# Rescheduling of the weight-block staging slots and their waits for the first pair, with a further small GpSimd operation around the cross-partition maximum

A Trainium2 kernel in raw Bass, reviewed for correctness before it was run.

## The reference

~~~python
import numpy as np
import jax
import jax.numpy as jnp
def _softmax(x, axis=-1):
    return jax.nn.softmax(x, axis=axis)
def _gelu(x):
    return jax.nn.gelu(x, approximate=True)
def _silu(x):
    return jax.nn.silu(x)
def _sigmoid(x):
    return jax.nn.sigmoid(x)
def _layernorm(x, axis=-1, eps=1e-05):
    m = jnp.mean(x, axis=axis, keepdims=True)
    v = jnp.var(x, axis=axis, keepdims=True)
    return (x - m) / jnp.sqrt(v + eps)
def _scatter_add(tgt, idx, src, axis=0):
    return tgt.at[idx].add(src)
def _segment_sum(src, seg, n):
    return jax.ops.segment_sum(src, seg, n)
kernel_name = 'mk_flamingo_gated_d1_seqx_r2_16b317'
def setup_inputs(seed: int=0):
    np.random.seed(seed)
    _w = jnp.asarray
    def _rec_inputs():
        import jax
        import jax.numpy as jnp
        _rk = jax.random.key(seed)
        x = -0.0003929 + 0.9999 * jax.random.normal(jax.random.fold_in(_rk, 1), (16, 256, 1024), jnp.float32)
        _lenS = 256 - jax.random.randint(jax.random.fold_in(_rk, 7), (16,), 0, max(1, 256 // 4) + 1, jnp.int32)
        _lenS2 = 256 - jax.random.randint(jax.random.fold_in(_rk, 8), (16,), 0, max(1, 256 // 4) + 1, jnp.int32)
        _ctx_1024P = jax.random.normal(jax.random.fold_in(_rk, 11), (16, 16, 512), jnp.float32)
        _ctx_1024c = jax.random.dirichlet(jax.random.fold_in(_rk, 511), 0.3 * jnp.ones((16,), jnp.float32), (16, 256))
        _ctx_1024t = jnp.einsum('bsk,bkd->bsd', _ctx_1024c, _ctx_1024P)
        _ctx_1024t = _ctx_1024t * jax.lax.rsqrt(jnp.mean(jnp.square(_ctx_1024t)) + 1e-12) * 0.953939
        ctx_1024 = 4.13588e-05 + 0.999923 * (_ctx_1024t + 0.3 * jax.random.normal(jax.random.fold_in(_rk, 611), (16, 256, 512), jnp.float32))
        _validS = jnp.arange(256)[None, :] < _lenS[:, None]
        _validS2 = jnp.arange(256)[None, :] < _lenS2[:, None]
        _causal = jnp.tril(jnp.ones((256, 256), dtype=bool))
        mask_Bx1x2048_ff1 = jnp.where(jnp.ones((16, 1, 1024), dtype=bool), 1.0, 0.0).astype(jnp.float32)
        mask_Bx1x1024_ff1 = jnp.where(jnp.ones((16, 1, 512), dtype=bool), 1.0, 0.0).astype(jnp.float32)
        _g = jax.random.normal(jax.random.fold_in(_rk, 9001), (2, 1), jnp.float32)
        _g = jnp.sign(_g) * jnp.maximum(jnp.abs(_g), 1.0) + (_g == 0) * 1.0
        g_xattn = _g[0]
        g_ffn = _g[1]
        return (x, ctx_1024, mask_Bx1x2048_ff1, mask_Bx1x1024_ff1, g_xattn, g_ffn)
    x, ctx_1024, mask_Bx1x2048_ff1, mask_Bx1x1024_ff1, g_xattn, g_ffn = _rec_inputs()
    def _L0_xattn_setup():
        import jax, jax.numpy as jnp
        import numpy as np
        B, E, COND, TX, TY, H = (16, 256, 256, 1024, 512, 8)
        D = E // H
        SCALE = float(E // H ** 0.5)
        EPS = 1e-05
        def _ws(w):
            m = w.mean(axis=1, keepdims=True)
            v = w.var(axis=1, keepdims=True)
            return (w - m) * jax.lax.rsqrt(v + EPS)
        def _conv(x, w, b, mask):
            out = jnp.einsum('oc,bct->bot', _ws(w), x) + b[None, :, None]
            return out * mask
        key = jax.random.key(seed)
        ks = jax.random.split(key, 12)
        inp = {'x': jax.random.normal(ks[0], (B, E, TX), jnp.float32), 'y': jax.random.normal(ks[1], (B, COND, TY), jnp.float32), 'mask': jnp.ones((B, 1, TX), jnp.float32), 'mask_cond': jnp.ones((B, 1, TY), jnp.float32), 'wq': jax.random.normal(ks[2], (E, COND), jnp.float32) * 0.02, 'bq': jnp.zeros((E,), jnp.float32), 'wk': jax.random.normal(ks[3], (E, COND), jnp.float32) * 0.02, 'bk': jnp.zeros((E,), jnp.float32), 'wv': jax.random.normal(ks[4], (E, E), jnp.float32) * 0.02, 'bv': jnp.zeros((E,), jnp.float32), 'wo': jax.random.normal(ks[5], (E, E), jnp.float32) * 0.02, 'bo': jnp.zeros((E,), jnp.float32), 'gamma': jnp.ones((E,), jnp.float32), 'beta': jnp.zeros((E,), jnp.float32)}
        return inp
    _L0_xattn_all = _L0_xattn_setup()
    _L0_xattn_in = {k: v for k, v in _L0_xattn_all.items() if k in ('wq', 'bq', 'wk', 'bk', 'wv', 'bv', 'wo', 'bo', 'gamma', 'beta')}
    del _L0_xattn_all
    def _L0_ffn_setup():
        import jax, jax.numpy as jnp
        import numpy as np
        TOP_K = 2
        key = jax.random.key(seed)
        ks = jax.random.split(key, 5)
        B, S, D, INTER, E = (4, 1024, 1024, 1024, 8)
        x = jax.random.normal(ks[0], (B, S, D), dtype=jnp.float32)
        w1 = jax.random.normal(ks[1], (INTER, D), dtype=jnp.float32) * (1.0 / np.sqrt(D))
        w3 = jax.random.normal(ks[2], (INTER, INTER), dtype=jnp.float32) * (1.0 / np.sqrt(INTER))
        w2 = jax.random.normal(ks[3], (D, INTER), dtype=jnp.float32) * (1.0 / np.sqrt(INTER))
        wr = jax.random.normal(ks[4], (E, D), dtype=jnp.float32) * (1.0 / np.sqrt(D))
        return {'x': x, 'w1': w1, 'w3': w3, 'w2': w2, 'wr': wr}
    _L0_ffn_all = _L0_ffn_setup()
    _L0_ffn_in = {k: v for k, v in _L0_ffn_all.items() if k in ('w1', 'w3', 'w2', 'wr')}
    del _L0_ffn_all
    return {'x': x, 'ctx_1024': ctx_1024, 'mask_Bx1x2048_ff1': mask_Bx1x2048_ff1, 'mask_Bx1x1024_ff1': mask_Bx1x1024_ff1, 'g_xattn': g_xattn, 'g_ffn': g_ffn, 'L0_xattn_wq': _L0_xattn_in['wq'], 'L0_xattn_bq': _L0_xattn_in['bq'], 'L0_xattn_wk': _L0_xattn_in['wk'], 'L0_xattn_bk': _L0_xattn_in['bk'], 'L0_xattn_wv': _L0_xattn_in['wv'], 'L0_xattn_bv': _L0_xattn_in['bv'], 'L0_xattn_wo': _L0_xattn_in['wo'], 'L0_xattn_bo': _L0_xattn_in['bo'], 'L0_xattn_gamma': _L0_xattn_in['gamma'], 'L0_xattn_beta': _L0_xattn_in['beta'], 'L0_ffn_w1': _L0_ffn_in['w1'], 'L0_ffn_w3': _L0_ffn_in['w3'], 'L0_ffn_w2': _L0_ffn_in['w2'], 'L0_ffn_wr': _L0_ffn_in['wr']}
def reference(x, ctx_1024, mask_Bx1x2048_ff1, mask_Bx1x1024_ff1, g_xattn, g_ffn, L0_xattn_wq, L0_xattn_bq, L0_xattn_wk, L0_xattn_bk, L0_xattn_wv, L0_xattn_bv, L0_xattn_wo, L0_xattn_bo, L0_xattn_gamma, L0_xattn_beta, L0_ffn_w1, L0_ffn_w3, L0_ffn_w2, L0_ffn_wr):
    import jax
    import jax.numpy as jnp
    def _L0_xattn_ref(x, y, mask, mask_cond, wq, bq, wk, bk, wv, bv, wo, bo, gamma, beta):
        import jax, jax.numpy as jnp
        import numpy as np
        B, E, COND, TX, TY, H = (16, 256, 256, 1024, 512, 8)
        D = E // H
        SCALE = float(E // H ** 0.5)
        EPS = 1e-05
        def _ws(w):
            m = w.mean(axis=1, keepdims=True)
            v = w.var(axis=1, keepdims=True)
            return (w - m) * jax.lax.rsqrt(v + EPS)
        def _conv(x, w, b, mask):
            out = jnp.einsum('oc,bct->bot', _ws(w), x) + b[None, :, None]
            return out * mask
        q = _conv(y, wq, bq, mask_cond)
        k = _conv(y, wk, bk, mask_cond)
        v = _conv(x, wv, bv, mask)
        split = lambda t: t.reshape(t.shape[0], H, D, t.shape[-1])
        q, k, v = (split(q), split(k), split(v))
        scores = jax.nn.softmax(jnp.einsum('bhdt,bhet->bhde', q, k) / SCALE, axis=-1)
        out = jnp.einsum('bhde,bhet->bhdt', scores, v)
        out = out.reshape(out.shape[0], E, -1)
        out = _conv(out, wo, bo, mask) + x
        mu = out.mean(axis=1, keepdims=True)
        var = out.var(axis=1, keepdims=True)
        out = (out - mu) * jax.lax.rsqrt(var + EPS) * gamma[None, :, None] + beta[None, :, None]
        return out * mask
    def _L0_ffn_ref(x, w1, w3, w2, wr):
        import jax, jax.numpy as jnp
        import numpy as np
        TOP_K = 2
        B, S, D = x.shape
        xr = x.reshape(-1, D)
        route_probs = jax.nn.softmax(xr @ wr.T, axis=-1)
        routes_k, indices_k = jax.lax.top_k(route_probs, TOP_K)
        gates = routes_k / jnp.sum(routes_k, axis=-1, keepdims=True)
        h = jax.nn.silu(xr @ w1.T)
        h = jax.nn.silu(h @ w3.T)
        h = h @ w2.T
        out = jnp.zeros_like(xr)
        for k in range(TOP_K):
            out = out.at[indices_k[:, k]].add(gates[:, k:k + 1] * h)
        return out.reshape(B, S, D)
    x = x + jnp.tanh(g_xattn[0]) * _L0_xattn_ref(_layernorm(x, axis=-1), ctx_1024, mask_Bx1x2048_ff1, mask_Bx1x1024_ff1, L0_xattn_wq, L0_xattn_bq, L0_xattn_wk, L0_xattn_bk, L0_xattn_wv, L0_xattn_bv, L0_xattn_wo, L0_xattn_bo, L0_xattn_gamma, L0_xattn_beta)
    x = x + jnp.tanh(g_ffn[0]) * _L0_ffn_ref(_layernorm(x, axis=-1), L0_ffn_w1, L0_ffn_w3, L0_ffn_w2, L0_ffn_wr)
    return x
_drawn_inputs = setup_inputs
def setup_inputs(seed=0):
    import zlib
    import numpy as np
    out = dict(_drawn_inputs(seed))
    spreads = {'L0_xattn_bq': (0.0, 0.8),
     'L0_xattn_bk': (0.0, 0.8),
     'L0_xattn_bv': (0.0, 0.8),
     'L0_xattn_bo': (0.0, 0.8),
     'L0_xattn_gamma': (1.0, 0.2),
     'L0_xattn_beta': (0.0, 0.399)}
    factors = {}
    for name, (base, spread) in spreads.items():
        noise = np.random.default_rng([zlib.crc32(name.encode()), seed]).standard_normal(out[name].shape)
        drawn = base * np.exp(spread * noise) if base else spread * noise
        out[name] = jnp.asarray(drawn.astype(out[name].dtype))
    for name, factor in factors.items():
        out[name] = (out[name] * factor).astype(out[name].dtype)
    return out
~~~

## The kernel before

This version passed the check below.

Parts that the change does not touch are left out, as marked.

~~~python
from contextlib import ExitStack
import concourse.bass as bass
from concourse import mybir
ALU = mybir.AluOpType
ACT = mybir.ActivationFunctionType
AX = mybir.AxisListType
F32 = mybir.dt.float32
F16 = mybir.dt.float16
BF16 = mybir.dt.bfloat16
I32 = mybir.dt.int32
U32 = mybir.dt.uint32
RMAX = bass.bass_isa.ReduceOp.max
P = 128
NB = 16
S = 256
T = 1024
TC = 512
HD = 32
NE = 8
CH = S // P
TT = T // P
CT = TC // P
PAIRS = NB // 2
TOK = 2 * S
FT = T // P
KT = TOK // P
GROUPS = FT + 2 * KT
STAGES = 15
EPS = 1e-5
SCORE = 1.0 / float(S // 8 ** 0.5)
XS = 1024.0
WS = 1024.0
TS = 64.0
MS = 8.0
SMALL = 16 * 11
ROUTER = (4, 5, 6)
H1S = 2.0 ** -16
H2S = 2.0 ** -16
def build(nc, a, out):
    ctx = ExitStack()
    def sb(name, shape, dt=F32):
        return ctx.enter_context(nc.sbuf_tensor(name, shape, dt))
    def sem(name):
        return ctx.enter_context(nc.semaphore(name))
    def need(eng, s, count):
        if isinstance(count, int) and count <= 0:
            return
        eng.wait_ge(s, count)
    def w_slot(i):
        return ((3, 0), (4, 0), (0, 0), (1, 0), (2, 0), (4, 1), (0, 1), (1, 1),
                (2, 1), (0, 2), (1, 2), (2, 2), (0, 3), (2, 3), (0, 4), (2, 4))[i]
    def w_blocks(g):
        return {0: (6, 7), 1: (8, 9), 2: (10, 11, 12), 3: (13, 14), 4: (15,)}.get(g, ())
    def first_pair(j):
        return isinstance(j, int) and j == 0
    with ctx:
        w1b = sb("w1b", [P, FT, 2, T], F16)
        w3b = sb("w3b", [P, FT, 2, T], F16)
        w1_hi, w1_lo, w3_hi, w3_lo = w1b[:, :, 0], w1b[:, :, 1], w3b[:, :, 0], w3b[:, :, 1]
        w1f, w3f = (w[:, :, :, :].rearrange("p k a t -> p (k a t)").bitcast(F32) for w in (w1b, w3b))
        w1n = w1f.rearrange("p (k t) -> p k t", k=FT)
        w3n = w3f.rearrange("p (k f c) -> p k f c", k=FT, f=FT)
        w2t = w1f.rearrange("p (t n) -> p t n", t=FT)
        xt_hi = sb("xt_hi", [P, TT, TOK], F16)
        xt_lo = sb("xt_lo", [P, TT, TOK], F16)
        h1_hi = sb("h1_hi", [P, FT, TOK], F16)
        h1_lo = sb("h1_lo", [P, FT, TOK], F16)
        h2_hi = sb("h2_hi", [P, 3, TOK], F16)
        h2_lo = sb("h2_lo", [P, 3, TOK], F16)
        w_part = [[h[:, at].rearrange("p a n -> p (a n)")
                   for h, at in ((h2, slice(0, 2)), (h1, slice(4, 6)), (h1, slice(6, 8)), (h1, slice(0, 2)), (h1, slice(2, 4)))]
                  for h1, h2 in ((h1_hi, h2_hi), (h1_lo, h2_lo))]
        xbuf = sb("xbuf", [P, 2, 2, CH, T], F32)
        xa = [xbuf[:, 0, b] for b in range(2)]
        xs = [xbuf[:, 1, b] for b in range(2)]
        w2st = xbuf[:, :, :, :, :].rearrange("p a b c t -> p (a b c) t")
        x_hi = sb("x_hi", [P, 2, CH, T], F16)
        x_lo = sb("x_lo", [P, 2, CH, T], F16)
        mrow = sb("mrow", [P, 2, T])
        tok_hi = [x_hi[:, b] for b in range(2)]
        tok_lo = [mrow[:, b, :].bitcast(F16).rearrange("p (c t) -> p c t", c=CH) for b in range(2)]
        ya = [x_lo[:, b].rearrange("p c t -> p (c t)").bitcast(F32).rearrange("p (c t) -> p c t", c=CH)
              for b in range(2)]
        y_hi = [x_hi[:, b, 0, :].rearrange("p (c t) -> p c t", c=CH) for b in range(2)]
        y_lo = [x_hi[:, b, 1, :].rearrange("p (c t) -> p c t", c=CH) for b in range(2)]
        ub = sb("ub", [P, 2, 2048])
        qk = [ub[:, b, :].rearrange("p (t n) -> p t n", t=CT) for b in range(2)]
        u = [ub[:, b, :].rearrange("p (t n) -> p t n", t=TT) for b in range(2)]
        mtmp = sb("mtmp", [P, TC])
        act_t = sb("act_t", [P, 2, TOK])
        bv_b = act_t[:, 1, S:2 * S].rearrange("p (c n) -> p c n", c=CH)
        sblk = sb("sblk", [P, 2, CH, P])
        t1_hi = sb("t1_hi", [P, CH, S], F16)
        t1_lo = sb("t1_lo", [P, CH, S], F16)
        m_hi = sb("m_hi", [P, 2, CH, S], F16)
        m_lo = sb("m_lo", [P, 2, CH, S], F16)
        cb = sb("cb", [P, 2, S])
        bo_b = sb("bo_b", [P, S])
        qkb_b = sb("qkb_b", [P, 2 * S])
        wqk_hi = sb("wqk_hi", [P, CH, 2 * S], F16)
        wqk_lo = sb("wqk_lo", [P, CH, 2 * S], F16)
        wo_t = sb("wo_t", [P, CH, S])
        wv_hi = sb("wv_hi", [P, CH, S], F16)
        wv_lo = sb("wv_lo", [P, CH, S], F16)
        bv_hi = sb("bv_hi", [P, CH, P], F16)
        bv_lo = sb("bv_lo", [P, CH, P], F16)
        wr_t = sb("wr_t", [P, FT, 2 * NE], F16)
        acc = sb("acc", [P, FT, 2 * NE])
        ident = sb("ident", [P, P])
        mtab = sb("mtab", [P, PAIRS, 56])
        mcur = sb("mcur", [P, 56])
        m1c = mcur[:, 0:16].rearrange("p (b t) -> p b t", b=2)
        m2c = mcur[:, 16:32].rearrange("p (b t) -> p b t", b=2)
        m2s = mcur[:, 32:48].rearrange("p (b t) -> p b t", b=2)
        mcc = mcur[:, 48:56].rearrange("p (b t) -> p b t", b=2)
        minus = sb("minus", [P, 8])
        nhalf = sb("nhalf", [P, 8])
        bst = sb("bst", [P, 8, 6])
# ... lines 119 to 139 left out
        spare = sb("spare", [P, 1])
        pspare = sb("pspare", [P, 1])
        gd = sb("gd", [P, 4, KT])
        iot = sb("iot", [P, NE])
# ... lines 144 to 152 left out
        bank = [ctx.enter_context(nc.psum_tensor(f"bank{n}", [P, 512], F32)) for n in range(8)]
# ... lines 154 to 159 left out
        tok_in = [sem(f"tok_in{b}") for b in range(2)]
        w_turned = [sem(f"w_turned{n}") for n in range(5)]
        y_in = [sem(f"y_in{b}") for b in range(2)]
        names = """wqk_in wvo_in w1a_in w1b_in w3a_in w3b_in small_in
# ... lines 164 to 187 left out
        mats = [(wn[:, 2 * n:2 * n + 2, :], a[w].rearrange("(c p) n -> p c n", p=P))
                for n, w in enumerate(("wq", "wk", "wv", "wo"))]
        smalls = [(wrf, a["wr"]), (msk, a["mask"].rearrange("q o (t p) -> (q o t) p", p=P)),
                   (mskc, a["mask_cond"].rearrange("q o (t p) -> (q o t) p", p=P)),
# ... lines 192 to 201 left out
        def _(sp):
# ... lines 203 to 226 left out
            def turn(i):
                slot, used = w_slot(i)
                sp.wait_ge(sm["w_lo"], i + 1)
                for part, w in zip(w_part, (w1_hi, w1_lo) if i < FT else (w3_hi, w3_lo)):
                    sp.dma_start(w[:, i % FT, :].rearrange("c (f p) -> c f p", f=FT), part[slot], transpose=True)\
                        .then_inc(w_turned[slot], 16)
            def pair(j, last=False):
                if j == 1:
# ... lines 235 to 254 left out
                load_mask(0, b)
            for k in range(FT):
                sp.dma_start(w3n[:, k], a["w3"].rearrange("(f p) (k c) -> k p f c", p=P, c=P)[k])\
                    .then_inc(sm["w3" + "ab"[k // 4] + "_in"], 16)
            for b in range(2):
                load_y(1, b)
            for b in range(2):
                tokens(0, b)
                turn(b)
            store(0)
            for i in range(2, FT):
                turn(i)
            for b in range(2):
                load_mask(1, b)
            for j in range(1, PAIRS):
                pair(j, last=j == PAIRS - 1)
            for b in range(2):
                sp.wait_ge(out_done[b], 16 * PAIRS)
                sp.wait_ge(tok_in[b], 64 * PAIRS)
            sp.dma_start(w2st, a["w2"].rearrange("(f p) d -> p f d", p=P)).then_inc(sm["w2_in"], 16)
            sp.dma_start(wrs, out[0, 0:NE, :]).then_inc(sm["row_in"], 16)
            sp.wait_ge(sm["fin_ready"], 2)
            sp.dma_start(out[0, 0:NE, :], out8).then_inc(sm["fin_out"], 16)
            sp.wait_ge(sm["fin_out"], 16)
        @block.gpsimd
        def _(pool):
            pool.memset(ident[:, :], 0.0)
            pool.memset(nhalf[:, :], -0.5)
            pool.memset(minus[:, :], -1.0)
            pool.memset(sc[:, :, :], 0.0)
            pool.memset(ms[:, :, :], 0.0).then_inc(sm["sc_zero"], 1)
            pool.memset(sblk[:, :, :, :], 0.0)
            pool.memset(acc[:, :, :], 0.0).then_inc(sm["acc_ready"], 1)
            pool.memset(bv_b[:, :, :], 1.0)
            pool.iota(iot[:, :], pattern=[[1, NE]], base=0, channel_multiplier=0,
                      allow_small_or_imprecise_dtypes=True).then_inc(sm["s_zero"], 1)
            pool.wait_ge(sm["s_zero"], 1)
            pool.affine_select(out=ident[:, :], in_=ident[:, :], compare_op=ALU.not_equal, fill=1.0,
                               base=0, pattern=[[-1, P]], channel_multiplier=1).then_inc(sm["ident_set"], 1)
            def coefs(q, mvt, cot, n, eps, scale, what, used, mask=None):
                s_mv, s_var, s_rstd, s_coef = (sm[what + x] for x in ("_mv", "_var", "_rstd", "_coef"))
                pool.wait_ge(s_mv, q + 1)
                if used is not None:
                    need(pool, *used)
                pool.tensor_tensor(cot[:, 1, 0:n], mvt[:, 0:n, 0], minus[:, 0:n], ALU.mult)
                pool.tensor_scalar(cot[:, 0, 0:n], mvt[:, 0:n, 1], eps, scale ** -2, ALU.add, ALU.mult)\
                    .then_inc(s_var, 1)
                pool.wait_ge(s_var, q + 1)
                if mask is None:
                    pool.tensor_tensor(cot[:, 2, 0:n], cot[:, 0, 0:n], nhalf[:, 0:n], ALU.pow).then_inc(s_rstd, 1)
                else:
                    pool.tensor_tensor(cot[:, 4, 0:n], cot[:, 0, 0:n], nhalf[:, 0:n], ALU.pow)\
                        .then_inc(sm["cn_mask"], 1)
                    pool.wait_ge(sm["cn_mask"], q + 1)
                    pool.tensor_tensor(cot[:, 2, 0:n], cot[:, 4, 0:n], mask, ALU.mult).then_inc(s_rstd, 1)
                pool.wait_ge(s_rstd, q + 1)
                pool.tensor_tensor(cot[:, 3, 0:n], cot[:, 1, 0:n], cot[:, 2, 0:n], ALU.mult).then_inc(s_coef, 1)
            def y_largest(j):
                pool.wait_ge(sm["y_max"], 2 * j + 2)
                pool.tensor_tensor(pspare[:, :], minus[:, 0:1], minus[:, 0:1], ALU.mult)
                pool.partition_all_reduce(ms[:, 1, 0:2], ms[:, 0, 0:2], P, RMAX).then_inc(sm["y_all"], 1)
            def ln1(q, b):
                coefs(q, mv, co[:, b], CH, EPS, XS, "ln1", (sm["xs_ready"], q - 1))
            def x_low(q, b):
                pool.wait_ge(sm["xs_ready"], q + 1)
                for h in range(4):
                    n, at = h // 2, slice(TC * (h % 2), TC * (h % 2) + TC)
                    ins = pool.tensor_tensor(x_lo[:, b, n, at], xs[b][:, n, at], x_hi[:, b, n, at], ALU.subtract)
                ins.then_inc(sm["xlo_ready"], 1)
            def add_beta(j, b, c):
                q = 2 * j + b
                for n in (2 * c, 2 * c + 1):
                    h = slice(TC * (n % 2), TC * (n % 2) + TC)
                    if n == 0:
                        pool.wait_ge(mrow_in[b], 16 * (j + 1))
                        pool.wait_ge(sm["xs_ready"], q + 1)
                        pool.wait_ge(sm["gcol_set"], 1)
                        need(pool, sm["xpre_ready"], q)
                    else:
                        pool.wait_ge(sm["mtmp_step"], 7 * q + 2 * n)
                    pool.tensor_tensor(mtmp[:, :], mrow[:, b, h], gcol[:, 1, c:c + 1].broadcast_to([P, TC]), ALU.mult)\
                        .then_inc(sm["mtmp_step"], 1)
                    pool.wait_ge(sm["mtmp_step"], 7 * q + 2 * n + 1)
                    pool.tensor_tensor(xa[b][:, c, h], xa[b][:, c, h], mtmp[:, :], ALU.add)\
                        .then_inc(sm["mtmp_step" if n < 3 else "xpre_ready"], 1)
            def values(q, b):
                coefs(q, mvc, coc, TT, EPS * XS * XS, 1.0, "cn", (sm["v_ready"], TT * q), m1c[:, b, :])
            def second_norm(q):
                coefs(q, mv2, co2, CH, EPS, XS, "ln2", (sm["xs2_ready"], CH * q))
            def bias_part(q, b):
                pool.wait_ge(sm["sm_copy"], q + 1)
                pool.wait_ge(sm["bias_set"], 1)
                for h in range(4):
                    tt = slice(2 * h, 2 * h + 2)
                    ins = pool.tensor_tensor(u[b][:, tt, :], bo_b[:, :].unsqueeze(1).broadcast_to([P, 2, S]),
                                             m1c[:, b, tt].unsqueeze(2).broadcast_to([P, 2, S]), ALU.mult)
                ins.then_inc(sm["ub_part"], 1)
            def attention(j, s, jn=None):
                if s == 12 and jn is not None:
                    y_largest(jn)
                if s == 2:
                    pool.wait_ge(sm["s_ready"], 2 * j + 1)
                    ln1(2 * j, 0)
                    bias_part(2 * j, 0)
                    x_low(2 * j, 0)
                if s == 3:
                    ln1(2 * j + 1, 1)
                    pool.wait_ge(sm["s_ready"], 2 * j + 2)
                    bias_part(2 * j + 1, 1)
                    x_low(2 * j + 1, 1)
                if s == 6:
                    pool.wait_ge(sm["ub_ready"], 2 * j + 2)
                    add_beta(j, 0, 0)
                    add_beta(j, 0, 1)
                    add_beta(j, 1, 0)
                if s == 7:
                    values(2 * j, 0)
                    add_beta(j, 1, 1)
                if s == 8:
                    values(2 * j + 1, 1)
                if s in (9, 10):
                    second_norm(2 * j + s - 9)
            for n in range(2):
# ... lines 378 to 398 left out
        def _(pe):
# ... lines 400 to 462 left out
            def times_value(q, b, bks=att[2:4]):
                pe.wait_ge(sm["t1_evac"], q + 1)
                if isinstance(q, int) and q < 2:
                    pe.wait_ge(sm["wv_lo_set"], 1)
                    pe.wait_ge(sm["sm_copy"], q + 1)
# ... lines 468 to 470 left out
                for c in range(CH):
                    for g in range(CH):
                        for n, (left, right) in enumerate(parts):
                            mm = pe.matmul(bks[0][:, S * c:S * c + S], left[:, g, P * c:P * c + P], right[:, g, :],
                                           start=g == 0 and n == 0, stop=g == CH - 1 and n == 2)
                mm.then_inc(sm["mt_mm"], 1)
                if first_pair(q):
                    pe.wait_ge(sm["bv_lo_set"], 1)
                for g in range(CH):
                    for n, (left, right) in enumerate(((bv_hi, t1_hi), (bv_hi, t1_lo), (bv_lo, t1_hi))):
                        mm = pe.matmul(bks[1][:, 0:S], left[:, g, :], right[:, g, :],
                                       start=g == 0 and n == 0, stop=g == CH - 1 and n == 2)
                mm.then_inc(sm["cb_mm"], 1)
            def long_product(q, b, t):
# ... lines 485 to 488 left out
                    need(pe, sm["u_ready"], TT * q + t - 3)
                elif t >= 2:
                    pe.wait_ge(sm[("mt_lo", "cb_evac")[t - 2]], 1 if first_pair(q) else q + 2)
                bk = att[t % 4]
                for c in range(CH):
                    pe.transpose(bk[:, P * c:P * c + P], xs[b][:, c, P * t:P * t + P], ident[:, :])
                n = 0
                for c in range(CH):
                    for left, right in ((x_hi, m_hi), (x_hi, m_lo), (x_lo, m_hi)):
                        mm = pe.matmul(bk[:, S:2 * S], left[:, b, c, P * t:P * t + P], right[:, b, c, :],
                                       start=n == 0, stop=n == 5)
                        n += 1
                mm.then_inc(sm["e_mm"], 1)
            def attention_back(q, b, n):
                pe.wait_ge(sm["v_ready"], TT * q + 4 * (n % 2) + 4)
                if b == 1:
                    need(pe, sm["x2_ready"], 4 * q + n - 3)
                else:
                    need(pe, sm["u_ready"], TT * (q + 1) + 5 + n)
                for r in range(4):
                    mm = pe.transpose(att[n][:, P * r:P * r + P],
                                      u[b][:, 4 * (n % 2) + r, P * (n // 2):P * (n // 2) + P], ident[:, :])
                mm.then_inc(sm["f_mm"], 1)
            def attention(j, s, d):
                b = s % 2
                if s == 0 and d in (4, 5, 6, 7):
                    project(2 * j, 0, (4, 5, 6, 7).index(d))
                elif s == 2 and d in (3, 4, 6, 7):
                    project(2 * j + 1, 1, (3, 4, 6, 7).index(d))
                elif s in (1, 3) and d == 2:
                    scores(2 * j + s // 2, s // 2)
                elif s in (3, 4) and d == 4:
                    out_times_scores(2 * j + s - 3, s - 3)
                elif (s, d) in ((4, 0), (5, 2)):
                    times_value(2 * j + s - 4, s - 4)
                elif s in (7, 8):
                    b = s - 7
                    long_product(2 * j + b, b, d)
                elif s in (9, 10) and d % 2 == 0:
                    attention_back(2 * j + s - 9, s - 9, d // 2)
            def ffn(j, g, d):
                if g == GROUPS:
                    j, g = j + 1, 0
                bk = fbk[g % 2]
                if d == 0 and g == 0:
                    need(pe, sm["z_used"], GROUPS * j - 1)
                if d == 0 and g >= 1:
                    need(pe, sm["z_used"], GROUPS * j + g - 1)
                if g < FT:
                    if g == 0 and d == 0:
                        for b in range(2):
                            pe.wait_ge(tok_in[b], 64 * (j + 1))
                    if d == 0 and first_pair(j):
                        slot, used = w_slot(g)
                        pe.wait_ge(w_turned[slot], 32 * (used + 1))
                    f = slice(P * d, P * d + P)
                    parts = ((w1_hi[:, g, f], xt_hi[:, d, :]), (w1_hi[:, g, f], xt_lo[:, d, :]),
                             (w1_lo[:, g, f], xt_hi[:, d, :]))
                else:
                    if g == FT:
                        pe.wait_ge(sm["h_lo"], GROUPS * j + d + 1)
                    if g == FT and d == 0 and first_pair(j):
                        for slot, n in enumerate((5, 3, 5)):
                            pe.wait_ge(w_turned[slot], 32 * n)
                    k, f = (g - FT) // 2, slice(TOK * (g % 2), TOK * (g % 2) + TOK)
                    tok = slice(P * k, P * k + P)
                    parts = ((h1_hi[:, d, tok], w3_hi[:, d, f]), (h1_hi[:, d, tok], w3_lo[:, d, f]),
                             (h1_lo[:, d, tok], w3_hi[:, d, f]))
                for n, (left, right) in enumerate(parts):
                    mm = pe.matmul(bk[:, :], left, right, start=d == 0 and n == 0, stop=d == FT - 1 and n == 2)
                if d == FT - 1:
                    mm.then_inc(sm["z_mm"], 1)
            def router(j):
                for k in range(KT):
                    for d in range(FT):
                        for n, x in enumerate((xt_hi, xt_lo)):
                            mm = pe.matmul(rbk[:, 16 * k:16 * k + 16], x[:, d, P * k:P * k + P], wr_t[:, d, :],
                                           start=d == 0 and n == 0, stop=d == FT - 1 and n == 1)
                mm.then_inc(sm["rt_mm"], 1)
            def gated_sum(j, g):
                pe.wait_ge(sm["h_lo"], GROUPS * j + g + 1)
                if g == FT:
                    pe.wait_ge(sm["gates_ready"], j + 1)
                    pe.wait_ge(sm["acc_ready"], j + 1)
                k = (g - FT) // 2
                for m in range(4):
                    blk = 4 * (g % 2) + m
                    for n, h in enumerate((h2_hi, h2_lo)):
                        mm = pe.matmul(abk[:, 16 * blk:16 * blk + 16], h[:, g % 3, P * m:P * m + P], gts[:, k, :],
                                       start=g == FT and m == 0 and n == 0, stop=g == GROUPS - 1 and m == 3 and n == 1,
                                       skip_group_check=True)
                mm.then_inc(sm["acc_mm"], 1)
            def value_out(n):
                k, h = n // 2, n % 2
                if n == 0:
                    pe.wait_ge(sm["w2_in"], 16)
                need(pe, sm["w2_copy"], n - 3)
                for r in range(4):
                    mm = pe.transpose(att[n % 4][:, P * r:P * r + P], w2st[:, 4 * h + r, P * k:P * k + P], ident[:, :])
                mm.then_inc(sm["w2_tr"], 1)
            def group(j, g, ja=None):
                for d in range(FT):
                    if ja is not None:
                        attention(ja, g - 1, d)
                    ffn(j, g, d)
                if g == ROUTER[0]:
                    router(j)
                if g >= FT + 2:
                    gated_sum(j, g - 2)
                if g == 1 and not first_pair(j):
                    gated_sum(j - 1, GROUPS - 1)
            def result(ks):
                for h in range(2):
                    for k in ks:
                        mm = pe.matmul(att[h][0:NE, :], acs[:, k, :], w2t[:, k, 512 * h:512 * h + 512],
                                       start=k == 0, stop=k == FT - 1)
                    if k == FT - 1:
                        mm.then_inc(sm["fin_mm"], 1)
            y_columns(0)
            y_spread(0)
            ws_transposed(0)
            ws_transposed(1)
            smalls_transposed()
            pe.wait_ge(sm["ws_lo"], 2)
            for t in range(CT):
# ... lines 614 to 665 left out
        def _(act):
            def normed(q, b):
                act.wait_ge(sm["ln1_coef"], q + 1)
                if isinstance(q, int) and q < 2:
                    act.wait_ge(sm["qk_mm"], CT * (q + 1))
                for c in range(CH):
# ... lines 672 to 697 left out
            def w_high(i):
                slot, used = w_slot(i)
                if i % FT == 0:
                    act.wait_ge(sm["w_scale"], 2 + i // FT)
                need(act, w_turned[slot], 32 * used)
                src = w1n[:, i, :] if i < FT else w3n[:, i - FT].rearrange("p f c -> p (f c)")
                act.activation(w_part[0][slot], src, ACT.Copy, scale=sc[:, i // FT, 2:3]).then_inc(sm["w_hi"], 1)
            def y_high(j, b):
                act.wait_ge(sm["y_scale"], j + 1)
# ... lines 707 to 716 left out
            def m_high(q, b, bks=att[2:4]):
                act.wait_ge(sm["mt_mm"], q + 1)
                act.activation(m_hi[:, b], bks[0][:, :].rearrange("p (c n) -> p c n", c=CH), ACT.Copy,
                               scale=MS / (WS * TS)).then_inc(sm["mt_hi"], 1)
                act.wait_ge(sm["cb_mm"], q + 1)
                act.activation(cb[:, b, :], bks[1][:, 0:S], ACT.Copy, scale=fs[:, 4:5]).then_inc(sm["cb_evac"], 1)
            def t1_high(q, bk=att[3]):
                act.wait_ge(sm["t1_mm"], q + 1)
                act.activation(t1_hi[:, :, :], bk[:, :].rearrange("p (c n) -> p c n", c=CH), ACT.Copy,
                               scale=TS).then_inc(sm["t1_high"], 1)
            def v_normed(q, b):
                act.wait_ge(sm["cn_coef"], q + 1)
                for t in range(TT):
                    act.activation(u[b][:, t, :], u[b][:, t, :], ACT.Identity, bias=coc[:, 3, t:t + 1],
                                   scale=coc[:, 2, t:t + 1]).then_inc(sm["v_ready"], 1)
            def tokens_high(q, b):
                act.wait_ge(sm["ln2_coef"], q + 1)
                for c in range(CH):
                    for x, done in ((tok_hi, "tok_hi_set"), (xs, "xs2_ready")):
                        act.activation(x[b][:, c, :], xa[b][:, c, :], ACT.Identity, bias=co2[:, 3, c:c + 1],
                                       scale=co2[:, 2, c:c + 1]).then_inc(sm[done], 1)
            def attention(j, s):
                if s in (0, 2):
                    q_scaled(2 * j + s // 2, s // 2)
                if s == 3:
                    t1_high(2 * j)
                if s in (1, 3):
                    score_exp(2 * j + s // 2)
                if s in (4, 5):
                    m_high(2 * j + s - 4, s - 4)
                if s == 4:
                    normed(2 * j + 1, 1)
                    t1_high(2 * j + 1)
                if s in (8, 9):
                    v_normed(2 * j + s - 8, s - 8)
                if s in (10, 11):
                    tokens_high(2 * j + s - 10, s - 10)
            def attention_late(j, s, jn=None):
                if s in (13, 14) and jn is not None:
                    y_high(jn, s - 13)
                if s == 1:
                    normed(2 * j, 0)
            def ffn(j, g):
                first = g < FT
                act.wait_ge(sm["z_mm"], GROUPS * j + g + 1)
                act.activation(act_t[:, g % 2, :], fbk[g % 2][:, :], ACT.Tanh,
                               scale=fs[:, 0:1] if first else fs[:, 1:2]).then_inc(sm["th_ready"], 1)
                if g >= FT + 3:
                    act.wait_ge(sm["acc_mm"], 8 * j + g - FT - 2)
                act.wait_ge(sm["z_used"], GROUPS * j + g + 1)
                act.activation(h1_hi[:, g, :] if first else h2_hi[:, g % 3, :], act_t[:, g % 2, :], ACT.Copy,
                               scale=H1S if first else H2S).then_inc(sm["h_hi"], 1)
            def gates(j):
                act.wait_ge(sm["rt_gap"], j + 1)
                act.activation(gd[:, 1, :], gd[:, 0, :], ACT.Exp, scale=fs[:, 2:3]).then_inc(sm["rt_exp"], 1)
            def group(j, g, ja=None, w3=False, jn=None):
                if ja is not None and g > 0:
                    attention(ja, g - 1)
                if w3:
                    if g in (0, 2, 4, 6, FT):
                        n = (0, 2, 4, 6, FT).index(g)
                        act.wait_ge(w_turned[(3, 4, 1, 2, 0)[n]], (32, 64, 96, 160, 160)[n])
                    if g == FT:
                        act.wait_ge(sm["fs_set"], 2)
                ffn(j, g)
                if w3:
                    if g == 0:
                        load_next_x()
                    for i in w_blocks(g):
                        w_high(i)
                if ja is not None:
                    attention_late(ja, g - 1, jn)
                if g == ROUTER[1]:
                    gates(j)
            def load_next_x():
                for b in range(2):
                    act.wait_ge(out_done[b], 16)
                    act.wait_ge(sm["xs2_ready"], CH * (1 + b))
                    act.dma_start(xa[b], xd[2 + b]).then_inc(x_in[b], 16)
            def row_sums(k, blocks):
                for half in "ab":
                    act.wait_ge(sm[f"w{1 + 2 * k}{half}_in"], 64)
                if k == 1 and blocks[0] == 0:
                    act.wait_ge(sm["w_rows"], FT)
                for f in blocks:
                    spoil = (xt_hi, xt_lo)[f // 4][:, 2 * (f % 4):2 * (f % 4) + 2, :].rearrange("p a n -> p (a n)")
                    src = w1n[:, f, :]
                    if k == 1:
                        spoil, src = spoil.rearrange("p (k c) -> p k c", k=FT), w3n[:, :, f, :]
                    act.activation(spoil.bitcast(BF16), src, ACT.Abs,
                                   accum_out=wsum[:, k, f:f + 1]).then_inc(sm["w_rows"], 1)
            for dst, src in mats:
                w = "wqk_in" if dst is mats[0][0] or dst is mats[1][0] else "wvo_in"
                act.dma_start(dst, src).then_inc(sm[w], 16)
            for dst, src in smalls:
                act.dma_start(dst, src).then_inc(sm["small_in"], 16)
            ws_normed(range(0, 4))
            qk_high(0)
            qk_high(1)
            y_high(0, 0)
            y_high(0, 1)
            ws_normed(range(4, 8))
            v_high()
            act.wait_ge(sm["small_in"], SMALL)
            act.activation(tg[:, :], graw, ACT.Tanh).then_inc(sm["tg_set"], 1)
            q_scaled(0, 0)
            wo_copy()
            score_exp(0)
            q_scaled(1, 1)
            t1_high(0)
            small_high()
            normed(0, 0)
            m_high(0, 0)
            score_exp(1)
            t1_high(1, bk=rbk)
            normed(1, 1)
            row_sums(0, range(0, 3))
            m_high(1, 1, bks=(fbk[1], rbk))
            row_sums(0, range(3, FT))
            v_normed(0, 0)
            row_sums(1, range(0, 4))
            w_high(0)
            row_sums(1, range(4, FT))
# ... lines 840 to 865 left out
        def _(dve):
# ... lines 867 to 883 left out
            def y_scale(j):
                dve.wait_ge(sm["y_all"], j + 1)
                top = rbk[:, 2 * P:2 * P + 2] if isinstance(j, int) and j < 2 else ms[:, 1, 0:2]
                dve.tensor_scalar(ysc[:, 0, :], top, 1e-30, None, ALU.max).then_inc(sm["y_clamp"], 1)
                dve.wait_ge(sm["y_clamp"], j + 1)
# ... lines 889 to 976 left out
            def w_low(i):
                slot, used = w_slot(i)
                dve.wait_ge(sm["w_hi"], i + 1)
                src = w1n[:, i, :] if i < FT else w3n[:, i - FT].rearrange("p f c -> p (f c)")
                dve.scalar_tensor_tensor(out=w_part[1][slot], in0=src, scalar=sc[:, i // FT, 2:3], in1=w_part[0][slot],
                                         op0=ALU.mult, op1=ALU.subtract).then_inc(sm["w_lo"], 1)
            def scales(k):
# ... lines 984 to 1041 left out
            def attention_out(q, b, ts=range(TT)):
# ... lines 1043 to 1056 left out
                if ts[-1] < TT - 1:
                    return
                stats(TT - 1)
                dve.wait_ge(sm["u_stat"], TT * (q + 1))
# ... lines 1061 to 1167 left out
            def gates(j):
# ... lines 1169 to 1172 left out
                dve.wait_ge(sm["rt_idx2"], j + 1)
                for n, e in enumerate((e1t, e2t)):
                    ins = dve.tensor_tensor(e[:, :, :], iot[:, :].unsqueeze(1).broadcast_to([P, KT, NE]),
                                            topf[:, :, n].unsqueeze(2).broadcast_to([P, KT, NE]), ALU.is_equal)
# ... lines 1177 to 1180 left out
                dve.wait_ge(sm["rt_g2"], j + 1)
                for n, e in enumerate((e1t, e2t)):
                    ins = dve.tensor_tensor(e[:, :, :], e[:, :, :], gd[:, 2 + n, :].unsqueeze(2).broadcast_to([P, KT, NE]),
                                            ALU.mult)
# ... lines 1185 to 1192 left out
            def group(j, g, ja=None, w3=False, jn=None):
                if ja is not None and g > 0:
                    attention(ja, g - 1)
                if g == ROUTER[2]:
                    gates(j)
                ffn(j, g)
                if w3:
                    for i in w_blocks(g):
                        w_low(i)
                if g == 1 and not first_pair(j):
                    add_sums(j - 1)
                if g == 0 and ja is not None:
                    masks(ja)
                if jn is not None:
# ... lines 1207 to 1308 left out
_INS = {"x": "x", "ctx": "ctx_1024", "mask": "mask_Bx1x2048_ff1", "mask_cond": "mask_Bx1x1024_ff1",
# ... lines 1310 to 1314 left out
def kernel(**inputs):
# ... lines 1316 to 1321 left out
    for short, name in _INS.items():
        v = _np.ascontiguousarray(inputs[name])
        arrays[f"in_{short}_dram"] = v
        aps[short] = nc.dram_tensor(f"in_{short}_dram", v.shape, _mybir.dt.from_np(v.dtype), kind="ExternalInput").ap()
    out = nc.dram_tensor("out_0_dram", (NB, S, T), _mybir.dt.from_np(_np.dtype("float32")), kind="ExternalOutput").ap()
    build(nc, aps, out)
    r = _run(nc, [arrays], core_ids=[0])
    return r.results[0]["out_0_dram"]
~~~

## The change

The change spreads the conversion of the remaining `w1` and `w3` blocks over six groups of the first pair instead of five, so that no group carries three blocks. The staging slots are dealt out again to match, and ScalarE's waits before `h1` and `h2` are reused take the new counts. TensorE now waits for each `w3` block just before the contraction step that reads it, instead of waiting for all of them before the first step. GpSimd also runs a one-column operation straight after `partition_all_reduce`, so that the return to ordinary instructions happens while the engine has slack.

~~~diff
--- before.py
+++ after.py
@@ -47,11 +47,11 @@
             return
         eng.wait_ge(s, count)
     def w_slot(i):
         return ((3, 0), (4, 0), (0, 0), (1, 0), (2, 0), (4, 1), (0, 1), (1, 1),
-                (2, 1), (0, 2), (1, 2), (2, 2), (0, 3), (2, 3), (0, 4), (2, 4))[i]
+                (2, 1), (0, 2), (1, 2), (0, 3), (2, 2), (0, 4), (2, 3), (0, 5))[i]
     def w_blocks(g):
-        return {0: (6, 7), 1: (8, 9), 2: (10, 11, 12), 3: (13, 14), 4: (15,)}.get(g, ())
+        return {0: (6,), 1: (7, 8), 2: (9, 10), 3: (11, 12), 4: (13, 14), 5: (15,)}.get(g, ())
     def first_pair(j):
         return isinstance(j, int) and j == 0
     with ctx:
         w1b = sb("w1b", [P, FT, 2, T], F16)
@@ -312,8 +312,9 @@
             def y_largest(j):
                 pool.wait_ge(sm["y_max"], 2 * j + 2)
                 pool.tensor_tensor(pspare[:, :], minus[:, 0:1], minus[:, 0:1], ALU.mult)
                 pool.partition_all_reduce(ms[:, 1, 0:2], ms[:, 0, 0:2], P, RMAX).then_inc(sm["y_all"], 1)
+                pool.tensor_tensor(pspare[:, :], minus[:, 0:1], minus[:, 0:1], ALU.mult)
             def ln1(q, b):
                 coefs(q, mv, co[:, b], CH, EPS, XS, "ln1", (sm["xs_ready"], q - 1))
             def x_low(q, b):
                 pool.wait_ge(sm["xs_ready"], q + 1)
@@ -546,11 +547,11 @@
                              (w1_lo[:, g, f], xt_hi[:, d, :]))
                 else:
                     if g == FT:
                         pe.wait_ge(sm["h_lo"], GROUPS * j + d + 1)
-                    if g == FT and d == 0 and first_pair(j):
-                        for slot, n in enumerate((5, 3, 5)):
-                            pe.wait_ge(w_turned[slot], 32 * n)
+                    if g == FT and first_pair(j):
+                        slot, used = w_slot(FT + d)
+                        pe.wait_ge(w_turned[slot], 32 * (used + 1))
                     k, f = (g - FT) // 2, slice(TOK * (g % 2), TOK * (g % 2) + TOK)
                     tok = slice(P * k, P * k + P)
                     parts = ((h1_hi[:, d, tok], w3_hi[:, d, f]), (h1_hi[:, d, tok], w3_lo[:, d, f]),
                              (h1_lo[:, d, tok], w3_hi[:, d, f]))
@@ -774,9 +775,9 @@
                     attention(ja, g - 1)
                 if w3:
                     if g in (0, 2, 4, 6, FT):
                         n = (0, 2, 4, 6, FT).index(g)
-                        act.wait_ge(w_turned[(3, 4, 1, 2, 0)[n]], (32, 64, 96, 160, 160)[n])
+                        act.wait_ge(w_turned[(3, 4, 1, 2, 0)[n]], (32, 64, 96, 128, 192)[n])
                     if g == FT:
                         act.wait_ge(sm["fs_set"], 2)
                 ffn(j, g)
                 if w3:
~~~

## The check

The check is the build for the chip, then a run in the instruction-level simulator with its race detector on. The run must end, and the outputs must be finite and agree with the reference within bounds. The ways it can end:

A. it passes
B. a data race: two accesses to the same memory (SBUF, PSUM or DRAM) that nothing orders, a PSUM bank conflict among them
C. a semaphore race: a wait that different increments can meet, or an increment or clear that is not ordered with a wait and can change what the wait sees
D. deadlock or hang: instructions wait on each other for ever, whether the build finds the cycle, the simulator stops, or the run times out
E. NaN or inf turns up in an output or on the way
F. wrong values: finite, but they differ from the reference by more than the check allows
G. a read of memory that was never written or still holds another tile's data, or an access out of bounds
H. the build refuses the kernel: no space, an operand or instruction that the hardware rules do not allow, or a check of the builder such as low-precision accumulation
I. the chip stops the program with an error

## The review, before the run

**Slot table.** The new uses, in block order, are:
- slot 0: blocks 2, 6, 9, 11, 13, 15, `used` 0..5
- slot 1: blocks 3, 7, 10, `used` 0..2
- slot 2: blocks 4, 8, 12, 14, `used` 0..3
- slot 3: block 0
- slot 4: blocks 1, 5

Every `used` equals the number of earlier uses of that slot. Each turn issues two DMAs of 16, so the totals are 192, 96, 128, 32 and 64. ScalarE's new list `(32, 64, 96, 128, 192)` for slots `(3, 4, 1, 2, 0)` matches.

**Reuse of the staging memory.**
- Slot 1 is `h1[4:6]`. Its last block, 10, is staged in group 2, and ScalarE waits for 96 at group 4.
- Slot 2 is `h1[6:8]`. Its last block, 14, is staged in group 4, and the wait for 128 is at group 6.
- Slot 0 is `h2[0:2]`. Its last block, 15, is staged in group 5, and the wait for 192 is at group 8, before any `h2` write.
- The low halves follow: `w_low` waits on `w_hi`, which ScalarE raises only after `need(act, w_turned[slot], 32 * used)`.

**Deadlock.** Each `w_high` waits on a turn whose block was staged in an earlier group or in the prologue:
- block 9 on turn 6 (group 0)
- block 10 on turn 7 (group 1)
- block 11 on turn 9 (group 2)
- block 12 on turn 8 (group 1)
- block 13 on turn 11 (group 3)
- block 14 on turn 12 (group 3)
- block 15 on turn 13 (group 4)

Turn 7 now finishes a group later and holds back `load_mask(1, b)`. The visible user of `mrow` is `add_beta` at stage 6, which is group 7. The body of `pair(1)` is not shown. Its turns must already come before group 8, so one group of delay looks harmless.

**TensorE waits.** At `g == FT`, step `d` reads only `w3_hi[:, d]` and `w3_lo[:, d]`, which turn `8 + d` writes. The thresholds for `d` = 0..7 are 64, 96, 96, 128, 96, 160, 128 and 192. A slot's next turn cannot be issued before its previous count is full, so no partial increments can meet a threshold early. Groups after `FT` inherit all eight waits.

**Numerics, shapes, uninitialised reads.** Block contents, scales and layouts do not change. The new GpSimd operation reads `minus`, which is set at the start, and its result is not read in the code shown.

**Least trusted place: `pspare` in `y_largest`.** The function now runs, on one engine with no wait between:
- `pool.tensor_tensor(pspare[:, :], …)`
- `pool.partition_all_reduce(…).then_inc(sm["y_all"], 1)`
- `pool.tensor_tensor(pspare[:, :], …)`

Both `tensor_tensor` calls write the same 128×1 elements. The first raises no semaphore. `y_all` is raised by the reduction, but GpSimd does not wait on it before the second write. By the Trainium skill's GPSIMD Engine Reference, completion gates only whoever waits on the semaphore and does not hold back the next Pool instruction. Program order is therefore not a completion fence here.

The rest of the kernel treats same-engine reuse as needing a semaphore:
- `row_sums` gives each `f` its own `spoil` area. It then runs `act.wait_ge(sm["w_rows"], FT)`, a wait on ScalarE's own increments, before the second weight overwrites those areas. Write after write is its only apparent purpose.
- `add_beta` waits on GpSimd's own `mtmp_step` at `7 * q + 2 * n` before it overwrites `mtmp`.

The version before had one `pspare` write per pair. GpSimd's own waits in `coefs` (`s_var`, `s_rstd`) separated consecutive ones. The new pair of writes has no such wait. The value is a harmless constant, but a detector looks at ordering and not at values. The remaining doubt is whether same-engine GpSimd writes, or the reduction between them, count as ordered.

Chances: A 30, B 61, C 2, D 3, E 0.5, F 1, G 1, H 1, I 0.5.

Forecast: B.

## The result

The version failed with a data race.

~~~text
RaceCondition: Single-core race (core 0)
WRITE(pspare) without proper synchronization with prior op WRITE(pspare) which is Pool instruction #140, but this WRITE is only synchronized with Pool instructions through #139.
Prior Instruction I-699 :  PL TensorTensor wait:S[y_max]>=R[Pool_tmp_696] out=[dt.float32@pspare_set:[[1, 128], [1, 1]]] in=[dt.float32@minus_set:[[8, 128], [1, 1]], dt.float32@minus_set:[[8, 128], [1, 1]]] op=AluOpType.mult 
Current Instruction I-701 :  PL TensorTensor out=[dt.float32@pspare_set:[[1, 128], [1, 1]]] in=[dt.float32@minus_set:[[8, 128], [1, 1]], dt.float32@minus_set:[[8, 128], [1, 1]]] op=AluOpType.mult 
~~~

## The repair

A later version passed the same check. Against the failing version:

~~~diff
--- before.py
+++ after.py
@@ -132,19 +132,19 @@
         ms = sb("ms", [P, 2, 4])
         ysc = sb("ysc", [P, 3, 2])
         fs = sb("fs", [P, 5])
         lg = sb("lg", [P, KT, 2 * NE])
         lgs = sb("lgs", [P, KT, NE])
         top = sb("top", [P, KT, 8])
         topi = sb("topi", [P, KT, 8], U32)
         topf = sb("topf", [P, KT, 2])
         spare = sb("spare", [P, 1])
-        pspare = sb("pspare", [P, 1])
+        pspare = sb("pspare", [P, 2])
         gd = sb("gd", [P, 4, KT])
         iot = sb("iot", [P, NE])
         e1t = sb("e1t", [P, KT, NE])
         e2t = sb("e2t", [P, KT, NE])
         gts = sb("gts", [P, KT, 2 * NE], F16)
         acs = qkb_b[:, 0:FT * NE].rearrange("p (f n) -> p f n", f=FT)
         wrs = x_hi[0:NE, 0].rearrange("p c t -> p (c t)").bitcast(F32)
         wrf = xt_hi[0:NE, 0:4, :].rearrange("p a n -> p (a n)").bitcast(F32)
         yrow = act_t[0:2, 1, P:2 * P]
@@ -305,21 +305,21 @@
                 else:
                     pool.tensor_tensor(cot[:, 4, 0:n], cot[:, 0, 0:n], nhalf[:, 0:n], ALU.pow)\
                         .then_inc(sm["cn_mask"], 1)
                     pool.wait_ge(sm["cn_mask"], q + 1)
                     pool.tensor_tensor(cot[:, 2, 0:n], cot[:, 4, 0:n], mask, ALU.mult).then_inc(s_rstd, 1)
                 pool.wait_ge(s_rstd, q + 1)
                 pool.tensor_tensor(cot[:, 3, 0:n], cot[:, 1, 0:n], cot[:, 2, 0:n], ALU.mult).then_inc(s_coef, 1)
             def y_largest(j):
                 pool.wait_ge(sm["y_max"], 2 * j + 2)
-                pool.tensor_tensor(pspare[:, :], minus[:, 0:1], minus[:, 0:1], ALU.mult)
+                pool.tensor_tensor(pspare[:, 0:1], minus[:, 0:1], minus[:, 0:1], ALU.mult)
                 pool.partition_all_reduce(ms[:, 1, 0:2], ms[:, 0, 0:2], P, RMAX).then_inc(sm["y_all"], 1)
-                pool.tensor_tensor(pspare[:, :], minus[:, 0:1], minus[:, 0:1], ALU.mult)
+                pool.tensor_tensor(pspare[:, 1:2], minus[:, 0:1], minus[:, 0:1], ALU.mult)
             def ln1(q, b):
                 coefs(q, mv, co[:, b], CH, EPS, XS, "ln1", (sm["xs_ready"], q - 1))
             def x_low(q, b):
                 pool.wait_ge(sm["xs_ready"], q + 1)
                 for h in range(4):
                     n, at = h // 2, slice(TC * (h % 2), TC * (h % 2) + TC)
                     ins = pool.tensor_tensor(x_lo[:, b, n, at], xs[b][:, n, at], x_hi[:, b, n, at], ALU.subtract)
                 ins.then_inc(sm["xlo_ready"], 1)
             def add_beta(j, b, c):
~~~

## Which parts matter

Each of these was run through the same check:

- only the part of the repair at lines 141 to 141 (from `pspare = sb("pspare", [P, 1])`) of the failing version: was refused by the build ("AssertionError: tensor_tensor free size mismatch: AP[0] has 2 elements per partition, AP[1] has 1 elements per partition /   line 279, in build: @block.gpsimd /   line 396, in _: attention(i + 1, s, i + 2)")
- only the part of the repair at lines 314 to 316 (from `pool.tensor_tensor(pspare[:, :], minus[:, 0:1], minus[:, 0:1], ALU.mul`) of the failing version: was refused by the build ("IndexError: slice (Some(1), Some(2), None) for dimension 1 is out of range [0, 1] for [128, 1] /   line 279, in build: @block.gpsimd /   line 396, in _: attention(i + 1, s, i + 2)")

## Why

**The fault.** It lies in the changed `y_largest`, which runs three GpSimd instructions in a row:

- `pool.tensor_tensor(pspare[:, :], minus[:, 0:1], minus[:, 0:1], ALU.mult)`
- `pool.partition_all_reduce(ms[:, 1, 0:2], ms[:, 0, 0:2], P, RMAX).then_inc(sm["y_all"], 1)`
- `pool.tensor_tensor(pspare[:, :], minus[:, 0:1], minus[:, 0:1], ALU.mult)`

The third is new. It writes the same `[[1, 128], [1, 1]]` range of `pspare` as the first.

**How the message arises.** The prior instruction, I-699, carries `wait:S[y_max]>=R[Pool_tmp_696]`, so it is the first `tensor_tensor`, right after `pool.wait_ge(sm["y_max"], 2 * j + 2)`. The current one, I-701, has no wait and writes the same range, so it is the added line.

The detector counts I-699 as Pool instruction #140. It finds the current write synchronised only through #139, one short. I-699 raises no semaphore. The reduction after it raises `y_all`, but GpSimd does not wait for `y_all` before I-701. Nothing between the two writes can therefore advance the count past #139. The detector does not take program order on GpSimd as an ordering of these two writes.

The version before had a single `pspare` write per call and passed. In later trips GpSimd passes its own waits in `coefs`, such as `pool.wait_ge(s_var, q + 1)`, between one call's write and the next. That is how the code reads; no run isolates it.

**What the repair does.** It widens `pspare` to `[P, 2]` and gives the first operation column `0:1` and the second column `1:2`. The two writes no longer share a byte, so no ordering between them is needed. This removes the overlap and adds no wait. It does not suppress a check, although the value in `pspare` was never of use in the code shown.

**What the part runs show.** The two places of the repair need each other:

- The allocation alone was refused with `tensor_tensor free size mismatch`. `pspare[:, :]` then has 2 elements per partition against 1 in `minus[:, 0:1]`.
- The new slices alone were refused with an `IndexError`, because column `1:2` does not exist in a `[128, 1]` tensor.

Neither refusal shows the race again. The move to separate columns removes the overlap. The wider allocation makes the second column legal, and the slice on the first operation keeps its shapes equal.

**What has nothing to do with it.** The new `w_slot` and `w_blocks` tables, TensorE's waits per step at `g == FT`, and ScalarE's counts `(32, 64, 96, 128, 192)` are untouched by the repair. The later version passed with them in place.

**Not settled.** Two other cures were not run: dropping one of the two `tensor_tensor` calls, or adding `pool.wait_ge(sm["y_all"], j + 1)` before the second.

## On a chip

On the code shown only the checker objects: both instructions write the same product of `minus` with itself, and no line shown reads `pspare`, so either order leaves the same bytes. The Trainium skill's GPSIMD Engine Reference also has each Q7 core serve its own 16 partitions and finish its share of one instruction before starting the next, so each byte would be written twice by the same core. No chip run is shown, and the left-out lines could hold a reader.

## The review in hindsight

The review was right in letter, buffer and pair of lines. The deciding step was to ask what orders the two writes and to find nothing: "The first raises no semaphore. `y_all` is raised by the reduction, but GpSimd does not wait on it before the second write." It backed this with the kernel's own habit, the self-wait on `w_rows` in `row_sums` and on `mtmp_step` in `add_beta`, and with the earlier version's single write per call. It also set aside the equal values, since "a detector looks at ordering and not at values".

The skill page was cited correctly, but it reaches less far than it may seem. Its warning concerns an instruction that reads partitions a different core wrote. Here both writes fall on the same partitions, hence on the same cores. The page supports saying that completion does not hold back the next Pool instruction, but not a hazard between these two writes on silicon. For what the detector would object to, the precedent in the code is the closer support.

The slot and count arithmetic was borne out: those lines are unchanged in the version that passed.

## What to carry to other kernels

When an instruction is added only for its side effect on the engine, treat its scratch output as a real buffer: list every other read and write of those bytes and find the wait that orders each pair. The detector in this check did not accept program order on GpSimd for two writes to the same bytes, even though both write the same constant. A separate column for each of the two writes removed the overlap here; a later call writes the same column again, so check what orders that pair too. The allocation and the slices had to change together, as the two refused builds show.
